# A change to a kernel

A Trainium2 kernel in raw Bass. Each change is traced through the code before it is run; then its result is given, and at the end why.

## The inputs

From the reference program:

~~~python
kernel_name = 'mk_macaron_d2_jaxref_r8_f95d7f'
~~~

The reference program's inputs, by name, type and shape:

~~~text
L0_attn_x: float32 [32, 256, 128]
L0_attn_Wq: float32 [128, 128]
L0_attn_bq: float32 [128]
L0_attn_Wd: float32 [128, 32]
L0_attn_bd: float32 [32]
L0_attn_Wu: float32 [32, 256]
L0_attn_bu: float32 [256]
L0_attn_Wo: float32 [128, 128]
L0_attn_bo: float32 [128]
L0_ffn_weight: float32 [128, 128]
L0_ffn_aux_weight1: float32 [128, 128]
L0_ffn_aux_weight2: float32 [128, 128]
L0_ffn_bias: float32 [128]
L1_attn_Q: float32 [64, 128, 16]
L1_attn_K: float32 [64, 128, 16]
L1_attn_V: float32 [64, 128, 16]
L1_attn_W: float32 [128, 64, 16]
L1_ffn_w_freq_real: float32 [128, 128]
L1_ffn_w_freq_imag: float32 [128, 128]
L1_ffn_bias: float32 [128]
~~~

## The kernel

This version passes the check below. Parts that the changes do not touch are left out, as marked.

~~~python
import concourse.bass as bass
import numpy as np
from concourse import mybir
from contextlib import ExitStack
F32 = mybir.dt.float32
F32R = mybir.dt.float32r
BF16 = mybir.dt.bfloat16
ALU = mybir.AluOpType
ACT = mybir.ActivationFunctionType
AX = mybir.AxisListType
B, T, D = 32, 256, 128
P = 128
TILES = B * T // P
BT = T // P
G = 16
GT = TILES // G
GB = B // G
GW = GT * D
H0, R = 16, 32
E0 = D // H0
H, DQ, DV = 16, 64, 64
PAIRS = H // 2
EPS = 1e-5
Z_EPS = 1e-6
MASKED = -3.0e38
SCORE_SCALE = 1.0 / D
OUT_SCALE = 1.0 / H
LEAD = 5
class Count:
    def __init__(self, i, step=1, base=0):
        self.i, self.step, self.base = i, step, base
    def __add__(self, n):
        return Count(self.i, self.step, self.base + n)
    __radd__ = __add__
    def __sub__(self, n):
        return self + -n
    def __mul__(self, n):
        return Count(self.i, self.step * n, self.base * n)
    __rmul__ = __mul__
def count(n):
    return n.i * n.step + n.base if isinstance(n, Count) else n
def phases(eng, plan, early={}):
    def turn(stages, t):
        for lead, f in stages:
            if 0 <= t + lead < G:
                f(t + lead, (t + lead) % 2)
    last = (G - LEAD) // 2
    before = []
# ... lines 49 to 61 left out
        before = stages
    for t in range(G - LEAD, G):
        turn(before, t)
def batches(eng, batch):
    batch(0, 0, first=True)
    batch(1, 1)
    with eng.bass.Fori(1, B // 2 - 1, engines=[eng.engine], head_slot={eng.engine: 0}) as i:
        for j in range(2):
            batch(Count(i, 2, j), j)
    batch(B - 2, 0)
    batch(B - 1, 1, last=True)
def has_batch(b):
    return isinstance(b, Count) or b < B
def above_0(n):
    return isinstance(n, Count) or n > 0
def build(nc, x, Wq, bq, Wd, bd, Wu, bu, Wo, bo, W1, W2, W3, ffn_bias, Q, K, V, W, w_re, w_im, fft_bias, dft, out):
    ctx = ExitStack()
    with ctx:
        def sb(name, shape, dt=F32):
            return ctx.enter_context(nc.sbuf_tensor(name, shape, dt))
        def sem(name):
            return ctx.enter_context(nc.semaphore(name))
# ... lines 84 to 93 left out
        FFN_B, FFT_B, BO_B, KV_B = 0, D, 2 * D, 3 * D
# ... lines 95 to 114 left out
        pause = sb("pause", [P, 7])
        z_bst = sb("z_bst", [P, BT, 6]); z_mv = sb("z_mv", [P, BT, 2]); z_veps = sb("z_veps", [P, BT])
        z_rstd = sb("z_rstd", [P, BT]); z_xn = sb("z_xn", [P, BT * D]); z_xT = sb("z_xT", [P, T])
        xn = sb("xn", [P, 2, GW])
        xT = sb("xT", [P, 2, GW])
# ... lines 120 to 132 left out
        pT = sb("pT", [P, 2, 2, 3, P])
        vv = space[:, 0:2 * BT * H * DV].rearrange("p (r t n) -> p r t n", r=2, t=BT)
        y_ring = space[:, 2 * BT * H * DV:]
        yT = y_ring.rearrange("p (r a t) -> p r a t", r=2, a=PAIRS)
        ps = ctx.enter_context(nc.psum_tensor("ps", [P, 8, 512], F32))
# ... lines 138 to 151 left out
        s_done = sem("s_done"); max_ready = sem("max_ready"); exp_ready = sem("exp_ready")
        rinv_ready = sem("rinv_ready"); pn_ready = sem("pn_ready"); pt_done = sem("pt_done")
        pTa_ready = sem("pTa_ready"); pTb_ready = sem("pTb_ready")
        pv_done = sem("pv_done"); y_ready = sem("y_ready")
        v_done = sem("v_done"); v_ready = sem("v_ready"); w_done = sem("w_done")
        xhi_ready = sem("xhi_ready"); xlo_ready = sem("xlo_ready")
        z_stats_done = sem("z_stats_done"); z_mv_ready = sem("z_mv_ready"); z_veps_ready = sem("z_veps_ready")
        z_rstd_ready = sem("z_rstd_ready"); z_xn_ready = sem("z_xn_ready"); z_tr_done = sem("z_tr_done")
        z_xT_ready = sem("z_xT_ready"); out_ready = sem("out_ready"); out_done = sem("out_done")
        block = ctx.enter_context(nc.Block())
        FFN_LOADS, SMALL_LOADS, BIAS_LOADS = 3, 9, 4
        X_LOADS = (0, 2, 5, G)
        def xg(g, t=0, n=GT):
            return x_all[:, bass.ds(count(g * GW + t * D), n * D)]
        def xb(b, t=0, n=BT):
            return x_all[:, bass.ds(count(b * (BT * D) + t * D), n * D)]
        LIN_Q, LIN_KV, LIN_C, LIN_N, LIN_O = 1, 2, 4, 5, 7
        kv = ps[:, LIN_KV:LIN_KV + 2, :].rearrange("p b (t n) -> p (b t) n", n=2 * P)
        num_den = ps[:, LIN_N:LIN_N + 2, :].rearrange("p b (t n) -> p (b t) n", n=2 * P)
        BANK_OUT = 5
        def y_turned(g):
            return LIN_O if isinstance(g, int) and g == G - 1 else 0
        V_BANKS, W_BANKS = (4, 7), (0, 6)
        BANK_QK, BANK_S, BANK_X, BANK_T, BANK_Y = 0, 1, 5, 6, 7
        FIRST_V_BANKS = (BANK_X, BANK_T)
        FFN1, LIN, FFN2, SPEC1 = range(4)
        SOFT = 4 * G
        ACT_TILES = {FFN1: 2, LIN: 3, FFN2: 2, SPEC1: 2}
        X_TURN, LN_TURN, W_TURN, V_TURN, Z_TURN = 2, 4, 3, 6, 6
        def pr_of(p):
            return 0 if p % 2 == 0 else 1 + p % PAIRS // 2 % 2
        W_STEPS = ((0, 6), (6, 12), (12, 16))
        QK_SCALES = (SCORE_SCALE, 1.0)
        @block.sync
        def _(sp):
            def tiles_of(a, b0, b1):
                return a[b0:b1].rearrange("b (t p) d -> p (b t) d", p=P)
            for k, w in enumerate((W1, W2, W3)):
                sp.dma_start(w123_s[:, k, :], w).then_inc(in_ffn, 16)
            for loaded, g0, g1 in zip(in_x, X_LOADS, X_LOADS[1:]):
                if g0 == X_LOADS[2]:
                    for dst, src in ((bd_s[:], bd.unsqueeze(1)), (wd_s[:], Wd), (wu_s[:], Wu), (wq_s[:], Wq), (wo_s[:], Wo),
                                     (wre_s[:], w_re), (wim_s[:], w_im), (dft_s[:].rearrange("p a d -> p (a d)"), dft)):
                        sp.dma_start(dst, src).then_inc(in_small, 16)
                sp.dma_start(x_all[:, g0 * GW:g1 * GW].rearrange("p (t d) -> p t d", d=D), tiles_of(x, g0 * GB, g1 * GB)).then_inc(loaded, 16)
            sp.dma_start(q_raw, Q.rearrange("q d h -> q (d h)")).then_inc(in_qk, 16)
            sp.dma_start(k_raw, K.rearrange("q d h -> q (d h)")).then_inc(in_qk, 16)
            sp.dma_start(v_raw, V.rearrange("q d h -> q (d h)")).then_inc(in_vw, 16)
            sp.dma_start(w_raw, W.rearrange("d v h -> d (v h)")).then_inc(in_vw, 16)
            with sp.Fori(0, G) as i:
                g = Count(i)
                sp.wait_ge(out_ready, count(GB * g + GB))
                sp.dma_start(out[bass.ds(count(g * GB), GB)].rearrange("b (t p) d -> p (b t) d", p=P),
                             xg(g).rearrange("p (t d) -> p t d", d=D)).then_inc(out_done, 16)
            sp.wait_ge(out_done, 16 * G)
        @block.gpsimd
        def _(pool):
# ... lines 209 to 215 left out
            nc.gpsimd.memset(vones[:], 1.0)
            pool.wait_ge(pool_step, 3)
            nc.gpsimd.affine_select(out=ident[:], in_=ident[:], compare_op=ALU.not_equal, fill=1.0, base=0,
                                    pattern=[[-1, P]], channel_multiplier=1).then_inc(pool_const, 1)
# ... lines 220 to 222 left out
            nc.gpsimd.affine_select(out=hm, in_=hm, compare_op=ALU.is_ge, fill=0.0, base=0,
                                    pattern=[[0, GB], [-E0, H0], [0, E0]], channel_multiplier=1).then_inc(pool_step, 1)
            pool.wait_ge(pool_step, 4)
            nc.gpsimd.affine_select(out=hm, in_=hm, compare_op=ALU.is_ge, fill=0.0, base=E0 - 1,
                                    pattern=[[0, GB], [E0, H0], [0, E0]], channel_multiplier=-1).then_inc(pool_const, 1)
            POOL0 = 4
            def inv_std(n, j, w):
                pool.wait_ge(mv_ready, count(n + 1))
                if above_0(n - 1):
                    pool.wait_ge(xn_ready, count(n - 1))
                if w == GT and above_0(n - 1):
                    pool.wait_ge(xn_act_ready, count(n - 1))
                if w == GT:
                    nc.gpsimd.tensor_tensor(neg_mean[:, j, :], mv[:, j, :, 0], minus_1[:], ALU.mult).then_inc(neg_mean_ready, 1)
                nc.gpsimd.tensor_tensor(veps[:, j, 0:w], mv[:, j, 0:w, 1], eps_t[:, 0:w], ALU.add).then_inc(pool_step, 1)
                pool.wait_ge(pool_step, count(n + (POOL0 + 1)))
                nc.gpsimd.tensor_tensor(rstd[:, j, 0:w], veps[:, j, 0:w], half_neg[:, 0:w], ALU.pow).then_inc(rstd_ready, 1)
                if w == GT:
                    pool.wait_ge(rstd_ready, count(n + 1))
                    pool.wait_ge(neg_mean_ready, count(n + 1))
                    nc.gpsimd.tensor_tensor(shift[:, j, :], neg_mean[:, j, :], rstd[:, j, :], ALU.mult).then_inc(shift_ready, 1)
            def g_inv_std(phase):
                return lambda g, j: inv_std(g + phase * G, j, GT)
            phases(pool, [[(5, g_inv_std(phase))] for phase in (FFN1, LIN, FFN2, SPEC1)])
            def scale_probs(n, j, buf):
                pool.wait_ge(rinv_ready, count(n + 1))
                r = rinv[:, j, :].rearrange("p (h q) -> p h q", h=2)
                nc.gpsimd.tensor_tensor(pr[:, buf, :, 0, :], pr[:, buf, :, 0, :],
                                        r[:, :, 0:1].to_broadcast([P, 2, P]), ALU.mult)
                nc.gpsimd.tensor_tensor(pr[:, buf, :, 1:3, :].rearrange("p h b k -> p h (b k)"),
                                        pr[:, buf, :, 1:3, :].rearrange("p h b k -> p h (b k)"),
                                        r[:, :, 1:2].to_broadcast([P, 2, 2 * P]), ALU.mult).then_inc(pn_ready, 1)
            pool.wait_ge(in_vw, 32)
            nc.gpsimd.tensor_copy(w_heads.rearrange("d (h v) -> d h v", h=H),
                                  w_raw.rearrange("d (v h) -> d h v", h=H)).then_inc(w_heads_ready, 1)
            def z_inv_std(b):
                pool.wait_ge(z_mv_ready, count(b + 1))
                if above_0(b):
                    pool.wait_ge(z_xn_ready, count(b))
                nc.gpsimd.tensor_tensor(z_veps[:], z_mv[:, :, 1], eps_t[:, 0:BT], ALU.add).then_inc(z_veps_ready, 1)
                pool.wait_ge(z_veps_ready, count(b + 1))
                nc.gpsimd.tensor_tensor(z_rstd[:], z_veps[:], half_neg[:, 0:BT], ALU.pow).then_inc(z_rstd_ready, 1)
            inv_std(SOFT, 0, BT)
            inv_std(SOFT + 1, 1, BT)
            def batch(b, jb, first=False, last=False):
                for p in range(PAIRS):
                    scale_probs(b * PAIRS + p, p % 2, pr_of(p))
                    if p == LN_TURN and has_batch(b + 2):
                        inv_std(b + (SOFT + 2), jb, BT)
                    if p == Z_TURN and not first:
                        z_inv_std(b - 1)
            batches(pool, batch)
            z_inv_std(B - 1)
        @block.vector
        def _(dve):
            nc.vector.memset(bias_bf[:], 0.0)
            nc.vector.memset(kvrow[:], 0.0)
            steps = [0]
            def rowstep(ins):
                steps[0] += 1
                ins.then_inc(su_row, 1)
                dve.wait_ge(su_row, count(steps[0]))
            def split(cur, at, n):
                for part in range(3):
                    piece = bias_bf[32 * part:32 * part + 1, at:at + n]
                    rowstep(nc.vector.tensor_copy(piece, cur))
                    if part < 2:
                        nxt = rest[:, part, 0:n]
                        rowstep(nc.vector.tensor_copy(nxt, piece))
                        rowstep(nc.vector.tensor_tensor(nxt, cur, nxt, ALU.subtract))
                        cur = nxt
            def bias_parts():
                dve.wait_ge(in_bias, 16 * BIAS_LOADS)
                rowstep(nc.vector.tensor_scalar(rows[:, FFT_B:FFT_B + D], rows[:, FFT_B:FFT_B + D], 0.5, None, ALU.mult))
                split(rows[:, 0:3 * D], 0, 3 * D)
                nc.vector.memset(kvrow[:, 0:1], 0.0).then_inc(bias_ready, 1)
            def bias_of_keys_values():
                dve.wait_ge(su_ev, 5)
                nc.vector.tensor_tensor(wkv_lo[:], ps[:, 4, 0:2 * D], wkv_hi[:].bitcast(F32), ALU.subtract)
                nc.vector.tensor_tensor(wq_lo[:], wq_s[:], wq_hi[:].bitcast(F32), ALU.subtract).then_inc(wlin_ready, 1)
                dve.wait_ge(su_pe, 5)
                bu_kv = rows[0:1, KV_B:KV_B + 2 * D].rearrange("p (h s e) -> p s h e", s=2, e=E0)
# ... lines 305 to 322 left out
            def normalise(n, xs, w, j):
                dve.wait_ge(rstd_ready, count(n + 1))
                if above_0(n - 1):
                    dve.wait_ge(tr_done, count(n - 1))
                for t in range(w):
                    last = nc.vector.tensor_scalar(xn[:, j, t * D:(t + 1) * D], xs(t), mv[:, j, t, 0:1],
                                                   rstd[:, j, t:t + 1], ALU.subtract, ALU.mult)
                last.then_inc(xn_ready, 1)
            def g_stats(phase):
                def f(g, j):
                    if phase == FFN1 and isinstance(g, int) and g in X_LOADS:
                        dve.wait_ge(in_x[X_LOADS.index(g)], 16)
                    stats(g + phase * G, lambda t: xg(g, t, 1), GT, j, 0 if phase == FFN1 else g + ((phase - 1) * G + 1))
                return f
            def g_norm(phase):
                return lambda g, j: normalise(g + phase * G, lambda t: xg(g, t, 1), GT - ACT_TILES[phase], j)
            def add_tanh(k):
                def f(g, j):
                    dve.wait_ge(th_ready, count(g + (k * G + 1)))
                    nc.vector.scalar_tensor_tensor(out=xg(g), in0=th[:, j, :], scalar=0.5, in1=xg(g),
                                                   op0=ALU.mult, op1=ALU.add).then_inc(x_ready, 1)
                return f
            def add_bank(done, base, bank):
                def f(g, j):
                    dve.wait_ge(done, count(g + (base + 1)))
                    nc.vector.tensor_tensor(xg(g), ps[:, bank(j), :], xg(g), ALU.add).then_inc(x_ready, 1)
                return f
            def phi_k(g, j):
                dve.wait_ge(v0_ready, count(g + 1))
                if above_0(g):
                    dve.wait_ge(ctx_done, count(g))
                nc.vector.scalar_tensor_tensor(out=phk[:], in0=ek[:], scalar=1.0, in1=kv[:, :, 0:P],
                                               op0=ALU.min, op1=ALU.max).then_inc(phk_ready, 1)
            def phi_q(g, j):
                dve.wait_ge(eq_ready, count(g + 1))
                if above_0(g - 1):
                    dve.wait_ge(nd_done, count(g - 1))
                nc.vector.scalar_tensor_tensor(out=phq[:, j, :], in0=eq[:], scalar=1.0, in1=rq[:],
                                               op0=ALU.min, op1=ALU.add).then_inc(phq_ready, 1)
            def x_lin_low(g, j):
                dve.wait_ge(xT_ready, count(g + (G + 1)))
                if isinstance(g, Count) or g >= 2:
                    dve.wait_ge(q_done, count(g - 1))
                    dve.wait_ge(kv_done, count(g - 1))
                nc.vector.tensor_tensor(xl_lo[:, j, :], ps[:, 0, :], xl_hi[:, j, :].bitcast(F32), ALU.subtract).then_inc(xllo_ready, 1)
            def context_mask(g, j):
                dve.wait_ge(ctx_done, count(g + 1))
                if above_0(g):
                    dve.wait_ge(nd_done, count(g))
                c = ps[:, LIN_C, :].rearrange("p (b n) -> p b n", b=GB)
                nc.vector.tensor_tensor(cbd[:, :, 0:P], c[:, :, 0:P], head_mask[:], ALU.mult)
                nc.vector.tensor_tensor(cbd[:, :, P:], head_mask[:].rearrange("p b (h e) -> p b h e", e=E0)[:, :, :, 0],
                                        c[:, :, P:P + 1].to_broadcast([P, GB, H0]), ALU.mult).then_inc(cbd_ready, 1)
            def z_and_y(g, j):
                dve.wait_ge(nd_done, count(g + 1))
                nc.vector.tensor_scalar(den[:], num_den[:, :, P:P + H0], Z_EPS, None, ALU.add).then_inc(den_ready, 1)
                dve.wait_ge(den_ready, count(g + 1))
                nc.vector.reciprocal(zr[:], den[:]).then_inc(zr_ready, 1)
                dve.wait_ge(zr_ready, count(g + 1))
                if above_0(g):
                    dve.wait_ge(y0t_done, count(g))
                nc.vector.tensor_tensor(y0[:].rearrange("p t (h e) -> p t h e", e=E0),
                                        num_den[:, :, 0:P].rearrange("p t (h e) -> p t h e", e=E0),
                                        zr[:].unsqueeze(3).to_broadcast([P, GT, H0, E0]), ALU.mult).then_inc(y0_ready, 1)
            phases(dve, [[(3, g_norm(FFN1)), (5, g_stats(FFN1)), (0, add_tanh(0))],
                         [(1, context_mask), (1, phi_q), (4, g_norm(LIN)), (5, g_stats(LIN)), (3, x_lin_low), (2, phi_k), (1, z_and_y),
                          (0, add_bank(mm_done, G, lambda j: LIN_O))],
                         [(3, g_norm(FFN2)), (5, g_stats(FFN2)), (0, add_tanh(1))],
                         [(3, g_norm(SPEC1)), (5, g_stats(SPEC1)), (0, add_bank(mm_done, 3 * G, lambda j: BANK_OUT + j))]],
                   early={-2: bias_parts, 1: bias_of_keys_values})
            def ln_soft_stats(b, j):
                stats(b + SOFT, lambda t: xb(b, t, 1), BT, j, 4 * G)
            def ln_soft_norm(b, j):
                normalise(b + SOFT, lambda t: xb(b, t, 1), BT, j)
            def x_low(b, j):
                dve.wait_ge(xhi_ready, count(b + 1))
                nc.vector.tensor_tensor(x_lo[:, j, :], ps[:, BANK_X, 0:T], x_hi[:, j, :].bitcast(F32), ALU.subtract).then_inc(xlo_ready, 1)
            def qk_low(n, j):
                dve.wait_ge(qkhi_ready, count(n + 1))
                if above_0(2 * n - 2):
                    dve.wait_ge(s_done, count(2 * n - 2))
                nc.vector.tensor_tensor(qk_lo[:, j], qk_raw[:, P:] if j == 0 else ps[:, BANK_QK, P:],
                                        qk_hi[:, j].bitcast(F32), ALU.subtract).then_inc(qklo_ready, 1)
            def mask_scores(n, j):
                if above_0(2 * n - 2):
                    dve.wait_ge(exp_ready, count(2 * n - 2))
                for h in range(2):
                    dve.wait_ge(s_done, count(2 * n + (1 + h)))
                    nc.vector.memset(pause[:, 2 * j + h:2 * j + h + 1], 0.0)
                    for qt in range(2):
                        w = (qt + 1) * P
                        o = ps[:, BANK_S + 2 * j + h, qt * P:qt * P + w]
                        last = nc.vector.tensor_tensor_reduce(o, o, mask[:, T - w:T], -1.0, -MASKED, ALU.add, ALU.min,
                                                              neg_max[:, j, 2 * h + qt:2 * h + qt + 1])
                    last.then_inc(max_ready, 1)
            def inv_sum(n, j):
                dve.wait_ge(exp_ready, count(2 * n + 2))
                if above_0(n - 1):
                    dve.wait_ge(pn_ready, count(n - 1))
                nc.vector.reciprocal(rinv[:, j, :], rsum[:, j, :]).then_inc(rinv_ready, 1)
            def probs_T(n, j):
                dve.wait_ge(pt_done, count(n + 1))
                if above_0(n - 1):
                    dve.wait_ge(pv_done, count(n - 1))
                nc.vector.tensor_copy(pT[:, j].rearrange("p h b q -> p (h b q)")[:, 0:512],
                                      ps[:, BANK_T, :]).then_inc(pTa_ready, 1)
            def add_z(b, w_after=None):
                dve.wait_ge(w_done, count(b + 1 if w_after is None else w_after))
                nc.vector.tensor_tensor(xb(b), ps[:, BANK_X, 0:BT * D], xb(b), ALU.add).then_inc(x_ready, 1)
            def add_spectral(b, w_after):
                dve.wait_ge(w_done, count(w_after))
                nc.vector.tensor_tensor(xb(b), ps[:, BANK_X, BT * D:], xb(b), ALU.add).then_inc(out_ready, 1)
            def z_stats(b):
                dve.wait_ge(x_ready, count(b + (SOFT + 1)))
                nc.vector.memset(pause[:, 6:7], 0.0)
                for t in range(BT):
                    last = nc.vector.bn_stats(z_bst[:, t, :], xb(b, t, 1))
                last.then_inc(z_stats_done, 1)
                dve.wait_ge(z_stats_done, count(b + 1))
                nc.vector.memset(pause[:, 5:6], 0.0)
                for t in range(BT):
                    last = nc.vector.bn_aggr(z_mv[:, t, :], z_bst[:, t, :])
                last.then_inc(z_mv_ready, 1)
            def z_norm(b):
                dve.wait_ge(z_rstd_ready, count(b + 1))
                if above_0(b):
                    dve.wait_ge(z_tr_done, count(b))
                for t in range(BT):
                    last = nc.vector.tensor_scalar(z_xn[:, t * D:(t + 1) * D], xb(b, t, 1), z_mv[:, t, 0:1],
                                                   z_rstd[:, t:t + 1], ALU.subtract, ALU.mult)
                last.then_inc(z_xn_ready, 1)
            def qk_weights_low():
                for i in range(4):
                    dve.wait_ge(su_hi, count(i + 1))
                    at = slice(512 * (i % 2), 512 * (i % 2) + 512)
                    nc.vector.scalar_tensor_tensor(out=wqk_lo[:, i // 2, at], in0=ps[:, i, :], scalar=QK_SCALES[i // 2],
                                                   in1=wqk_hi[:, i // 2, at].bitcast(F32),
                                                   op0=ALU.mult, op1=ALU.subtract).then_inc(su_lo, 1)
            def v_low():
                for i in range(2):
                    dve.wait_ge(su_hi, count(4 + i + 1))
                    nc.vector.tensor_tensor(v_lo[:, 512 * i:512 * i + 512], ps[:, V_BANKS[i], :],
                                            v_hi[:, 512 * i:512 * i + 512].bitcast(F32), ALU.subtract).then_inc(su_lo, 1)
            ln_soft_stats(0, 0)
            ln_soft_norm(0, 0)
            ln_soft_stats(1, 1)
            qk_weights_low()
            x_low(0, 0)
            v_low()
            ln_soft_norm(1, 1)
            qk_low(0, 0)
            qk_low(1, 1)
            mask_scores(0, 0)
            mask_scores(1, 1)
            def batch(b, jb, first=False, last=False):
                for p in range(0, PAIRS, 2):
                    n = b * PAIRS + p
                    inv_sum(n, 0)
                    if p == 0 and above_0(b - 1):
                        z_norm(b - 2)
                    if p == LN_TURN and has_batch(b + 2):
                        ln_soft_stats(b + 2, jb)
                    if p == Z_TURN and not first:
                        z_stats(b - 1)
                    if p == X_TURN and not last:
                        x_low(b + 1, 1 - jb)
                    if not (first and p == 0):
                        probs_T(n - 1, 1)
                    if not (last and p == PAIRS - 2):
                        qk_low(n + 2, 0)
                    if p + 1 == LN_TURN + 3 and has_batch(b + 2):
                        ln_soft_norm(b + 2, jb)
                    if not (last and p == PAIRS - 2):
                        qk_low(n + 3, 1)
                    if p + 1 == W_TURN + 2 and not first:
                        add_z(b - 1)
                        if above_0(b - 1):
                            add_spectral(b - 2, b)
                    probs_T(n, 0)
                    inv_sum(n + 1, 1)
                    if not (last and p == PAIRS - 2):
                        mask_scores(n + 2, 0)
                        mask_scores(n + 3, 1)
            batches(dve, batch)
            z_norm(B - 2)
            probs_T(B * PAIRS - 1, 1)
            add_spectral(B - 2, B)
            add_z(B - 1, B + 1)
            z_stats(B - 1)
            z_norm(B - 1)
            add_spectral(B - 1, B + 2)
        @block.scalar
        def _(act):
            for done, dst, src in ((in_bias, rows[:, FFN_B:FFN_B + D], ffn_bias.unsqueeze(0)), (in_small, bq_col[:], bq.unsqueeze(1)),
                                   (in_bias, rows[:, FFT_B:FFT_B + D], fft_bias.unsqueeze(0)),
                                   (in_bias, rows[:, BO_B:BO_B + D], bo.unsqueeze(0)), (in_bias, rows[:, KV_B:KV_B + 2 * D], bu.unsqueeze(0))):
                act.dma_start(dst, src).then_inc(done, 16)
            act.wait_ge(su_pe, 1)
            nc.scalar.copy(wt_s[:, 0:2, :].rearrange("p a d -> p (a d)"), ps[:, 0, 0:2 * D]).then_inc(su_ev, 1)
            act.wait_ge(su_pe, 2)
            nc.scalar.copy(w23[:], ps[:, 2, 0:D]).then_inc(su_ev, 1)
            act.wait_ge(su_pe, 3)
            nc.scalar.copy(wc[:], ps[:, 3, 0:D]).then_inc(su_ev, 1)
            def small_out():
                act.wait_ge(su_pe, 4)
                nc.scalar.copy(wt_s[0:R, 2, :], ps[0:R, 2, 0:D])
                nc.scalar.copy(abT[:, 0, :], ps[:, 3, 0:D])
                nc.scalar.mul(abT[:, 1, :], ps[:, 3, D:2 * D], -1.0).then_inc(su_ev, 1)
                act.wait_ge(su_pe, 5)
                nc.scalar.copy(wkv_hi[:], ps[:, 4, 0:2 * D])
                nc.scalar.copy(wq_hi[:], wq_s[:])
                nc.scalar.mul(circ[:], ps[:, 2, D:2 * D], 0.5 / D).then_inc(su_ev, 1)
            def qk_weights_high():
                for i in range(4):
                    act.wait_ge(su_pe, count(6 + i))
                    nc.scalar.mul(wqk_hi[:, i // 2, 512 * (i % 2):512 * (i % 2) + 512], ps[:, i, :], QK_SCALES[i // 2]).then_inc(su_hi, 1)
            def v_high():
                for i in range(2):
                    act.wait_ge(su_pe, count(10 + i))
                    nc.scalar.copy(v_hi[:, 512 * i:512 * i + 512], ps[:, V_BANKS[i], :]).then_inc(su_hi, 1)
            def w_out():
                for i in range(2):
                    act.wait_ge(su_pe, count(12 + i))
                    nc.scalar.mul(wz[:, 4 * i:4 * i + 4, :].rearrange("p h d -> p (h d)"), ps[:, W_BANKS[i], :], OUT_SCALE).then_inc(su_ev, 1)
            def act_norm(phase):
# ... lines 548 to 572 left out
            def tanh(phase, k):
                def f(g, j):
                    act.wait_ge(mm_done, count(g + (phase * G + 1)))
                    if above_0(g + (phase * G - 1)):
                        act.wait_ge(x_ready, count(g + (phase * G - 1)))
                    nc.scalar.activation(th[:, j, :], ps[:, BANK_OUT + j, :], ACT.Tanh).then_inc(th_ready, 1)
                return f
            def exp_k(g, j):
                act.wait_ge(kv_done, count(g + 1))
                if above_0(g):
                    act.wait_ge(phk_ready, count(g))
                nc.scalar.activation(ek[:], kv[:, :, 0:P], ACT.Exp, bias=-1.0).then_inc(ek_ready, 1)
            def values_lin(g, j):
                if above_0(g):
                    act.wait_ge(ctx_done, count(g))
                nc.scalar.copy(vones[:, :, 0:P], kv[:, :, P:2 * P]).then_inc(v0_ready, 1)
            def exp_q(g, j):
                act.wait_ge(q_done, count(g + 1))
                if above_0(g):
                    act.wait_ge(phq_ready, count(g))
                nc.scalar.activation(eq[:], ps[:, LIN_Q, :], ACT.Exp, bias=bq_col[:])
                nc.scalar.activation(rq[:], ps[:, LIN_Q, :], ACT.Relu, bias=bq_col[:]).then_inc(eq_ready, 1)
            def y0T_out(g, j):
                act.wait_ge(y0t_done, count(g + 1))
                act.wait_ge(mm_done, count(g + G))
                nc.scalar.copy(yT0[:], ps[:, y_turned(g), :]).then_inc(yT0_ready, 1)
            phases(act, [[(2, xT_out(FFN1)), (3, act_norm(FFN1)), (1, tanh(FFN1, 0))],
# ... lines 600 to 602 left out
                   early={0: small_out})
            def x_high(b, j):
                act.wait_ge(tr_done, count(b + (SOFT + 1)))
                if above_0(2 * PAIRS * (b - 1)):
                    act.wait_ge(s_done, count(2 * PAIRS * (b - 1)))
                nc.scalar.copy(x_hi[:, j, :], ps[:, BANK_X, 0:T]).then_inc(xhi_ready, 1)
            def qk_whole(n):
                act.wait_ge(qk_done, count(n + 1))
                if above_0(n - 1):
                    act.wait_ge(qklo_ready, count(n - 1))
                    act.wait_ge(s_done, count(2 * n - 2))
                nc.scalar.copy(qk_raw[:], ps[:, BANK_QK, :]).then_inc(qk_out, 1)
            def qk_high_even(n, evens):
                act.wait_ge(qk_out, count(evens))
                if above_0(2 * n - 2):
                    act.wait_ge(s_done, count(2 * n - 2))
                nc.scalar.copy(qk_hi[:, 0], qk_raw[:, P:]).then_inc(qkhi_ready, 1)
            def qk_high_odd(n):
                act.wait_ge(qk_done, count(n + 1))
                if above_0(2 * n - 2):
                    act.wait_ge(s_done, count(2 * n - 2))
                nc.scalar.copy(qk_odd[:], ps[:, BANK_QK, :].rearrange("p (s k) -> p s k", s=2)[:, :, 0:P])
                nc.scalar.copy(qk_hi[:, 1], ps[:, BANK_QK, P:]).then_inc(qkhi_ready, 1)
            def exp_head(n, j, h, buf):
                act.wait_ge(max_ready, count(2 * n + (1 + h)))
                if h == 0:
                    kept = n - 1 if buf == 0 else n - 3
                    if above_0(kept):
                        act.wait_ge(pt_done, count(kept))
                    if above_0(n - 1):
                        act.wait_ge(rinv_ready, count(n - 1))
                for qt in range(2):
                    w = (qt + 1) * P
                    at = 2 * h + qt
                    dst = pr[:, buf, h, 0, :] if qt == 0 else pr[:, buf, h, 1:3, :].rearrange("p b k -> p (b k)")
                    last = nc.scalar.activation(dst, ps[:, BANK_S + 2 * j + h, qt * P:qt * P + w], ACT.Exp,
                                                bias=neg_max[:, j, at:at + 1], scale=-1.0, accum_out=rsum[:, j, at:at + 1])
                last.then_inc(exp_ready, 1)
            def probs_T(n, j):
                act.wait_ge(pt_done, count(n + 1))
                if above_0(n - 1):
                    act.wait_ge(pv_done, count(n - 1))
                nc.scalar.copy(pT[:, j].rearrange("p h b q -> p (h b q)")[:, 512:768], ps[:, BANK_Y, j * T:(j + 1) * T]).then_inc(pTb_ready, 1)
            def values_out(b, j, c, bank=BANK_X):
                act.wait_ge(v_done, count(4 * b + (c + 1)))
                if c == 0:
                    if above_0(PAIRS * (b - 1)):
                        act.wait_ge(pv_done, count(PAIRS * (b - 1)))
                nc.scalar.copy(vv[:, j, c % 2, 512 * (c // 2):512 * (c // 2) + 512], ps[:, bank, :]).then_inc(v_ready, 1)
            def y_out(b, jb, p, first=False):
                act.wait_ge(pv_done, count(b * PAIRS + p))
                if p == 1 and above_0(b - 1):
                    act.wait_ge(w_done, count(b - 1))
                at = jb * PAIRS + p - 1
                if at > 0:
                    nc.scalar.copy(y_ring[:, (at - 1) * T:(at + 1) * T], ps[:, BANK_Y, :]).then_inc(y_ready, 1)
                else:
                    if not first:
                        nc.scalar.copy(yT[:, 1, PAIRS - 1, :], ps[:, BANK_Y, 0:T])
                    nc.scalar.copy(yT[:, 0, 0, :], ps[:, BANK_Y, T:2 * T]).then_inc(y_ready, 1)
            def last_y_out():
                act.wait_ge(pv_done, B * PAIRS)
                nc.scalar.copy(yT[:, 1, PAIRS - 1, :], ps[:, BANK_Y, 0:T]).then_inc(y_ready, 1)
            def z_xT_out(b, w_after=None):
                act.wait_ge(z_tr_done, count(b + 1))
                if above_0(b):
                    act.wait_ge(w_done, count(b + 1 if w_after is None else w_after))
                nc.scalar.copy(z_xT[:], ps[:, BANK_X, T:2 * T]).then_inc(z_xT_ready, 1)
            qk_weights_high()
            x_high(0, 0)
            v_high()
            w_out()
            qk_whole(0)
            qk_high_even(0, 1)
            for c in range(2):
                values_out(0, 0, c, FIRST_V_BANKS[c])
            qk_high_odd(1)
            exp_head(0, 0, 0, 0)
            exp_head(0, 0, 1, 0)
            def batch(b, jb, first=False, last=False):
                for p in range(0, PAIRS, 2):
                    n = b * PAIRS + p
                    if p > 0:
                        y_out(b, jb, p - 1, first)
                    elif not first:
                        y_out(b - 1, 1 - jb, PAIRS - 1)
                    if not (last and p == PAIRS - 2):
                        qk_whole(n + 2)
                    if p == 0:
                        values_out(b, jb, 2)
                    if p == X_TURN and above_0(b - 1):
                        z_xT_out(b - 2)
                    if p == X_TURN and not last:
                        x_high(b + 1, 1 - jb)
                    if p == V_TURN and not last:
                        values_out(b + 1, 1 - jb, 0)
                    if not (last and p == PAIRS - 2):
                        qk_high_even(n + 2, b * (PAIRS // 2) + (p // 2 + 2))
                    exp_head(n + 1, 1, 0, pr_of(p + 1))
                    if not (first and p == 0):
                        probs_T(n - 1, 1)
                    if not (last and p == PAIRS - 2):
                        qk_high_odd(n + 3)
                    exp_head(n + 1, 1, 1, pr_of(p + 1))
                    if p == 0:
                        values_out(b, jb, 3)
                    if p == V_TURN and not last:
                        values_out(b + 1, 1 - jb, 1)
                    probs_T(n, 0)
                    if not (last and p == PAIRS - 2):
                        exp_head(n + 2, 0, 0, 0)
                        exp_head(n + 2, 0, 1, 0)
            batches(act, batch)
            y_out(B - 1, 1, PAIRS - 1)
            z_xT_out(B - 2)
            probs_T(B * PAIRS - 1, 1)
            last_y_out()
            z_xT_out(B - 1, B + 1)
        @block.tensor
        def _(pe):
            mm, tr = nc.tensor.matmul, nc.tensor.transpose
            wu_kv = wu_s[:].rearrange("r (h s e) -> r s h e", s=2, e=E0)
            pe.wait_ge(pool_const, 3)
            pe.wait_ge(in_ffn, 16 * FFN_LOADS)
            tr(ps[:, 0, 0:D], w123_s[:, 0, :], ident[:])
            tr(ps[:, 0, D:2 * D], w123_s[:, 1, :], ident[:]).then_inc(su_pe, 1)
            pe.wait_ge(su_ev, 1)
            mm(ps[:, 2, 0:D], wt_s[:, 1, :], w123_s[:, 2, :], start=True, stop=True).then_inc(su_pe, 1)
            pe.wait_ge(su_ev, 2)
            mm(ps[:, 3, 0:D], wt_s[:, 0, :], w23[:], start=True, stop=True).then_inc(su_pe, 1)
            pe.wait_ge(su_ev, 3)
# ... lines 734 to 748 left out
            def qk_weights():
                pe.wait_ge(in_qk, 32)
                for i in range(4):
                    raw = (q_raw, k_raw)[i // 2].rearrange("q (d h) -> q h d", h=H)
                    for h in range(H // 2):
                        last = tr(ps[:, i, h * DQ:(h + 1) * DQ], raw[:, (i % 2) * (H // 2) + h, :], ident[0:DQ, 0:DQ])
                    last.then_inc(su_pe, 1)
            def v_weights():
                pe.wait_ge(in_vw, 32)
                v_h = v_raw.rearrange("v (d h) -> v h d", h=H)
                for h in range(H):
                    last = tr(ps[:, V_BANKS[h // 8], (h % 8) * DV:(h % 8 + 1) * DV], v_h[:, h, :], ident[0:DV, 0:DV])
                    if h % 8 == 7:
                        last.then_inc(su_pe, 1)
            def out_weights():
                pe.wait_ge(w_heads_ready, 1)
                pe.wait_ge(su_lo, 1)
                for p in range(PAIRS):
                    last = tr(ps[:, W_BANKS[p // 4], (p % 4) * D:(p % 4 + 1) * D], w_heads[:, p * P:(p + 1) * P], ident[:])
                    if p % 4 == 3:
                        last.then_inc(su_pe, 1)
# ... lines 770 to 792 left out
            def bias_rows(at, n):
                return bias_bf[:, at:at + n].unsqueeze(1).to_broadcast([P, 512 // n, n])
# ... lines 795 to 830 left out
            def queries(g, j):
                if above_0(g):
                    pe.wait_ge(eq_ready, count(g))
                o = ps[:, LIN_Q, :]
                mm(o, wq_hi[:], xl_hi[:, j, :], start=True, stop=False, skip_group_check=True)
                mm(o, wq_hi[:], xl_lo[:, j, :], start=False, stop=False, skip_group_check=True)
                mm(o, wq_lo[:], xl_hi[:, j, :], start=False, stop=True, skip_group_check=True).then_inc(q_done, 1)
# ... lines 838 to 875 left out
            phases(pe, [[(2, transpose(FFN1)), (1, product(FFN1, wc[:], FFN_B, th_ready, 0))],
# ... lines 877 to 880 left out
                   early={0: small_products})
            def x_transpose(b, j):
                pe.wait_ge(xn_ready, count(b + (SOFT + 1)))
                for t in range(BT):
                    last = tr(ps[:, BANK_X, t * P:(t + 1) * P], xn[:, j, t * D:(t + 1) * D], ident[:])
                last.then_inc(tr_done, 1)
            def qk_product(n, p, jb, j):
# ... lines 888 to 909 left out
            def probs_transpose(n, j, buf, y_calls):
                pe.wait_ge(pn_ready, count(n + 1))
                if above_0(n):
                    pe.wait_ge(pTa_ready, count(n))
                for k in range(6):
                    if k == 4 and above_0(n):
                        pe.wait_ge(pTb_ready, count(n))
                        pe.wait_ge(y_ready, count(y_calls))
                    to = ps[:, BANK_T, k * P:(k + 1) * P] if k < 4 else ps[:, BANK_Y, j * T + (k - 4) * P:j * T + (k - 3) * P]
                    last = tr(to, pr[:, buf, k // 3, k % 3, :], ident[:])
                last.then_inc(pt_done, 1)
            def values(b, j, c, bank=BANK_X):
                at = slice(512 * (c // 2), 512 * (c // 2) + 512)
                tok = slice((c % 2) * P, (c % 2 + 1) * P)
                mm(ps[:, bank, :], x_hi[:, j, tok], v_hi[:, at], start=True, stop=False, skip_group_check=True)
                mm(ps[:, bank, :], x_hi[:, j, tok], v_lo[:, at], start=False, stop=False, skip_group_check=True)
                mm(ps[:, bank, :], x_lo[:, j, tok], v_hi[:, at], start=False, stop=True, skip_group_check=True).then_inc(v_done, 1)
            def products(n, p, jb, j, half):
                pe.wait_ge(pTa_ready, count(n + 1))
                pe.wait_ge(pTb_ready, count(n + 1))
                for kt in range(BT):
                    for k in range(2):
                        h = 2 * p + k
                        last = mm(ps[k * DV:(k + 1) * DV, BANK_Y, half * T + kt * P:(half + 1) * T], vv[:, jb, kt, h * DV:(h + 1) * DV],
                                  pT[:, j, k, 0:2, :] if kt == 0 else pT[:, j, k, 2, :], start=(kt == 0), stop=(kt == 1),
                                  skip_group_check=True)
                last.then_inc(pv_done, 1)
            def project_out(b, j, steps, only=False):
                pe.wait_ge(y_ready, count(PAIRS // 2 * (b + 1) + 1))
                for k in range(*steps):
                    t, p = k // PAIRS, k % PAIRS
                    last = mm(ps[:, BANK_X, t * D:(t + 1) * D], yT[:, j, p, t * P:(t + 1) * P], wz[:, p, :],
                              start=(p == 0), stop=(p == PAIRS - 1), skip_group_check=True)
                if (only or not above_0(b)) and steps[1] == BT * PAIRS:
                    last.then_inc(w_done, 1)
            def spectral_transpose(b):
                pe.wait_ge(z_xn_ready, count(b + 1))
                for t in range(BT):
                    last = tr(ps[:, BANK_X, T + t * P:T + (t + 1) * P], z_xn[:, t * D:(t + 1) * D], ident[:])
                last.then_inc(z_tr_done, 1)
            def spectral_product(b):
                o = ps[:, BANK_X, BT * D:]
                mm(o.rearrange("p (t d) -> p t d", d=D), ones_bf[:, 0:P],
                   bias_bf[:, FFT_B:FFT_B + D].unsqueeze(1).to_broadcast([P, BT, D]), start=True, stop=False, skip_group_check=True)
                for t in range(BT):
                    last = mm(o[:, t * D:(t + 1) * D], z_xT[:, t * P:(t + 1) * P], circ[:], start=False, stop=True,
                              skip_group_check=True)
                last.then_inc(w_done, 1)
            qk_weights()
            pe.wait_ge(x_ready, 4 * G)
            x_transpose(0, 0)
            v_weights()
            out_weights()
            pe.wait_ge(su_lo, 4)
            pe.wait_ge(xlo_ready, 1)
            pe.wait_ge(su_ev, 6)
            qk_product(0, 0, 0, 0)
            pe.wait_ge(su_lo, 6)
            values(0, 0, 0)
            pe.wait_ge(su_ev, 7)
            values(0, 0, 1, FIRST_V_BANKS[1])
            pe.wait_ge(qk_out, 1)
            qk_product(1, 1, 0, 1)
            scores(0, 0, 0)
            scores(1, 0, 1)
            def batch(b, jb, first=False, last=False):
                for p in range(PAIRS):
                    n, j = b * PAIRS + p, p % 2
                    if not (last and p >= PAIRS - 2):
                        if p % 2 == 0:
                            pe.wait_ge(qklo_ready, count(n + 2))
                        else:
                            pe.wait_ge(qk_out, count(b * (PAIRS // 2) + (p // 2 + 2)))
                        qk_product(n + 2, (p + 2) % PAIRS, jb if p + 2 < PAIRS else 1 - jb, j)
                    if p < 2:
                        pe.wait_ge(v_ready, count(4 * b + (p + 2)))
                        values(b, jb, p + 2)
                    if p == X_TURN:
                        pe.wait_ge(v_ready, count(4 * (b + 1)))
                        if not last:
                            x_transpose(b + 1, 1 - jb)
                        if above_0(b - 1):
                            spectral_transpose(b - 2)
                    if p == W_TURN and not first:
                        if not last:
                            pe.wait_ge(xlo_ready, count(b + 2))
                        if above_0(b - 1):
                            pe.wait_ge(z_xT_ready, count(b - 1))
                    if W_TURN <= p < W_TURN + len(W_STEPS) and not first:
                        project_out(b - 1, 1 - jb, W_STEPS[p - W_TURN])
                    if p == W_TURN + len(W_STEPS) - 1 and above_0(b - 1):
                        spectral_product(b - 2)
                    if p == V_TURN and not last:
                        pe.wait_ge(xlo_ready, count(b + 2))
                        if not first:
                            pe.wait_ge(x_ready, count(b + SOFT))
                        if above_0(b - 1):
                            pe.wait_ge(out_ready, count(b - 1))
                    if p > V_TURN and not last:
                        pe.wait_ge(v_ready, count(4 * (b + 1) + (p - V_TURN)))
                    if p >= V_TURN and not last:
                        values(b + 1, 1 - jb, p - V_TURN)
                    if not (first and p == 0):
                        probs_transpose(n - 1, 1 - j, pr_of(p - 1), b * (PAIRS // 2) + p // 2)
                    if p % 2 == 1:
                        if not (last and p == PAIRS - 1):
                            scores(n + 1, jb if p + 1 < PAIRS else 1 - jb, 0)
                            scores(n + 2, jb if p + 2 < PAIRS else 1 - jb, 1)
                        pe.wait_ge(pTb_ready, count(n))
                        if p > 1:
                            products(n - 2, p - 2, jb, 1, 0)
                        elif not first:
                            products(n - 2, PAIRS - 1, 1 - jb, 1, 0)
                        products(n - 1, p - 1, jb, 0, 1)
            batches(pe, batch)
            pe.wait_ge(out_ready, B - 2)
            spectral_transpose(B - 2)
            probs_transpose(B * PAIRS - 1, 1, pr_of(PAIRS - 1), B * PAIRS // 2)
            pe.wait_ge(z_xT_ready, B - 1)
            spectral_product(B - 2)
            products(B * PAIRS - 1, PAIRS - 1, 1, 1, 0)
            pe.wait_ge(out_ready, B - 1)
            project_out(B - 1, 1, (0, BT * PAIRS), only=True)
            spectral_transpose(B - 1)
            pe.wait_ge(z_xT_ready, B)
            spectral_product(B - 1)
_INS = ["L0_attn_x", "L0_attn_Wq", "L0_attn_bq", "L0_attn_Wd", "L0_attn_bd", "L0_attn_Wu", "L0_attn_bu",
        "L0_attn_Wo", "L0_attn_bo", "L0_ffn_weight", "L0_ffn_aux_weight1", "L0_ffn_aux_weight2", "L0_ffn_bias",
        "L1_attn_Q", "L1_attn_K", "L1_attn_V", "L1_attn_W", "L1_ffn_w_freq_real", "L1_ffn_w_freq_imag", "L1_ffn_bias"]
def dft_tables():
    a = 2 * np.pi / D * (np.arange(D)[:, None] * np.arange(D)[None, :] % D)
    return np.concatenate([np.cos(a), np.sin(a), -np.sin(a)], axis=1).astype(np.float32)
def kernel(**inputs):
# ... lines 1043 to 1046 left out
    for name in _INS:
        a = np.ascontiguousarray(inputs[name])
        arrays[name] = a
        args.append(nc.dram_tensor(name, a.shape, mybir.dt.from_np(a.dtype), kind="ExternalInput").ap())
    arrays["dft"] = dft_tables()
    args.append(nc.dram_tensor("dft", (D, 3 * D), F32, kind="ExternalInput").ap())
    args.append(nc.dram_tensor("out", (B, T, D), F32, kind="ExternalOutput").ap())
# ... lines 1054 to 1057 left out
~~~

## The check

Each version is built for the chip and then run in the instruction-level simulator with its race detector on. The run must end, and the outputs must be finite and agree with the reference within bounds. A version can fail by a data race, a semaphore race, a deadlock, NaN or inf, wrong values, a read of memory that it has not written, or a refusal by the build. The simulator fills memory that was never written with NaN and refuses most reads of bytes that still belong to an earlier tile.

## Change 1, to the kernel above

~~~diff
--- before.py
+++ after.py
@@ -258,7 +258,7 @@
             def z_inv_std(b):
                 pool.wait_ge(z_mv_ready, count(b + 1))
                 if above_0(b):
-                    pool.wait_ge(z_xn_ready, count(b))
+                    pool.wait_ge(z_xn_ready, count(BT * b))
                 nc.gpsimd.tensor_tensor(z_veps[:], z_mv[:, :, 1], eps_t[:, 0:BT], ALU.add).then_inc(z_veps_ready, 1)
                 pool.wait_ge(z_veps_ready, count(b + 1))
                 nc.gpsimd.tensor_tensor(z_rstd[:], z_veps[:], half_neg[:, 0:BT], ALU.pow).then_inc(z_rstd_ready, 1)
@@ -396,6 +396,8 @@
                 normalise(b + SOFT, lambda t: xb(b, t, 1), BT, j)
             def x_low(b, j):
                 dve.wait_ge(xhi_ready, count(b + 1))
+                if above_0(b - 2):
+                    dve.wait_ge(z_xT_ready, count(b - 2))
                 nc.vector.tensor_tensor(x_lo[:, j, :], ps[:, BANK_X, 0:T], x_hi[:, j, :].bitcast(F32), ALU.subtract).then_inc(xlo_ready, 1)
             def qk_low(n, j):
                 dve.wait_ge(qkhi_ready, count(n + 1))
@@ -426,6 +428,12 @@
                     dve.wait_ge(pv_done, count(n - 1))
                 nc.vector.tensor_copy(pT[:, j].rearrange("p h b q -> p (h b q)")[:, 0:512],
                                       ps[:, BANK_T, :]).then_inc(pTa_ready, 1)
+            def values_copy(b, j, c):
+                dve.wait_ge(v_done, count(4 * b + (c + 1)))
+                if c == 0:
+                    if above_0(PAIRS * (b - 1)):
+                        dve.wait_ge(pv_done, count(PAIRS * (b - 1)))
+                nc.vector.tensor_copy(vv[:, j, c % 2, 512 * (c // 2):512 * (c // 2) + 512], ps[:, BANK_X, :]).then_inc(v_ready, 1)
             def add_z(b, w_after=None):
                 dve.wait_ge(w_done, count(b + 1 if w_after is None else w_after))
                 nc.vector.tensor_tensor(xb(b), ps[:, BANK_X, 0:BT * D], xb(b), ALU.add).then_inc(x_ready, 1)
@@ -443,14 +451,13 @@
                 for t in range(BT):
                     last = nc.vector.bn_aggr(z_mv[:, t, :], z_bst[:, t, :])
                 last.then_inc(z_mv_ready, 1)
-            def z_norm(b):
-                dve.wait_ge(z_rstd_ready, count(b + 1))
-                if above_0(b):
-                    dve.wait_ge(z_tr_done, count(b))
-                for t in range(BT):
-                    last = nc.vector.tensor_scalar(z_xn[:, t * D:(t + 1) * D], xb(b, t, 1), z_mv[:, t, 0:1],
-                                                   z_rstd[:, t:t + 1], ALU.subtract, ALU.mult)
-                last.then_inc(z_xn_ready, 1)
+            def z_norm(b, t):
+                if t == 0:
+                    dve.wait_ge(z_rstd_ready, count(b + 1))
+                    if above_0(b):
+                        dve.wait_ge(z_tr_done, count(b))
+                nc.vector.tensor_scalar(z_xn[:, t * D:(t + 1) * D], xb(b, t, 1), z_mv[:, t, 0:1],
+                                        z_rstd[:, t:t + 1], ALU.subtract, ALU.mult).then_inc(z_xn_ready, 1)
             def qk_weights_low():
                 for i in range(4):
                     dve.wait_ge(su_hi, count(i + 1))
@@ -479,17 +486,23 @@
                     n = b * PAIRS + p
                     inv_sum(n, 0)
                     if p == 0 and above_0(b - 1):
-                        z_norm(b - 2)
+                        z_norm(b - 2, 0)
                     if p == LN_TURN and has_batch(b + 2):
                         ln_soft_stats(b + 2, jb)
                     if p == Z_TURN and not first:
                         z_stats(b - 1)
                     if p == X_TURN and not last:
                         x_low(b + 1, 1 - jb)
+                    if p == 0:
+                        values_copy(b, jb, 2)
+                    if p == V_TURN and not last:
+                        values_copy(b + 1, 1 - jb, 0)
                     if not (first and p == 0):
                         probs_T(n - 1, 1)
                     if not (last and p == PAIRS - 2):
                         qk_low(n + 2, 0)
+                    if p == 0 and above_0(b - 1):
+                        z_norm(b - 2, 1)
                     if p + 1 == LN_TURN + 3 and has_batch(b + 2):
                         ln_soft_norm(b + 2, jb)
                     if not (last and p == PAIRS - 2):
@@ -504,12 +517,14 @@
                         mask_scores(n + 2, 0)
                         mask_scores(n + 3, 1)
             batches(dve, batch)
-            z_norm(B - 2)
+            z_norm(B - 2, 0)
+            z_norm(B - 2, 1)
             probs_T(B * PAIRS - 1, 1)
             add_spectral(B - 2, B)
             add_z(B - 1, B + 1)
             z_stats(B - 1)
-            z_norm(B - 1)
+            z_norm(B - 1, 0)
+            z_norm(B - 1, 1)
             add_spectral(B - 1, B + 2)
         @block.scalar
         def _(act):
@@ -686,16 +701,12 @@
                         y_out(b, jb, p - 1, first)
                     elif not first:
                         y_out(b - 1, 1 - jb, PAIRS - 1)
+                    if p == X_TURN and not last:
+                        x_high(b + 1, 1 - jb)
                     if not (last and p == PAIRS - 2):
                         qk_whole(n + 2)
-                    if p == 0:
-                        values_out(b, jb, 2)
                     if p == X_TURN and above_0(b - 1):
                         z_xT_out(b - 2)
-                    if p == X_TURN and not last:
-                        x_high(b + 1, 1 - jb)
-                    if p == V_TURN and not last:
-                        values_out(b + 1, 1 - jb, 0)
                     if not (last and p == PAIRS - 2):
                         qk_high_even(n + 2, b * (PAIRS // 2) + (p // 2 + 2))
                     exp_head(n + 1, 1, 0, pr_of(p + 1))
@@ -943,7 +954,7 @@
                 if (only or not above_0(b)) and steps[1] == BT * PAIRS:
                     last.then_inc(w_done, 1)
             def spectral_transpose(b):
-                pe.wait_ge(z_xn_ready, count(b + 1))
+                pe.wait_ge(z_xn_ready, count(BT * b + BT))
                 for t in range(BT):
                     last = tr(ps[:, BANK_X, T + t * P:T + (t + 1) * P], z_xn[:, t * D:(t + 1) * D], ident[:])
                 last.then_inc(z_tr_done, 1)
@@ -975,6 +986,12 @@
             def batch(b, jb, first=False, last=False):
                 for p in range(PAIRS):
                     n, j = b * PAIRS + p, p % 2
+                    if p == X_TURN:
+                        pe.wait_ge(v_ready, count(4 * (b + 1)))
+                        if not last:
+                            x_transpose(b + 1, 1 - jb)
+                        if above_0(b - 1):
+                            spectral_transpose(b - 2)
                     if not (last and p >= PAIRS - 2):
                         if p % 2 == 0:
                             pe.wait_ge(qklo_ready, count(n + 2))
@@ -984,12 +1001,6 @@
                     if p < 2:
                         pe.wait_ge(v_ready, count(4 * b + (p + 2)))
                         values(b, jb, p + 2)
-                    if p == X_TURN:
-                        pe.wait_ge(v_ready, count(4 * (b + 1)))
-                        if not last:
-                            x_transpose(b + 1, 1 - jb)
-                        if above_0(b - 1):
-                            spectral_transpose(b - 2)
                     if p == W_TURN and not first:
                         if not last:
                             pe.wait_ge(xlo_ready, count(b + 2))
~~~

### Trace

1. Hunks in order.
- `z_inv_std`: the `z_xn_ready` wait changes from `b` to `BT * b`.
- `x_low`: a new wait on `z_xT_ready` at `b - 2`.
- `values_copy`: new on DVE. It reads `ps[:, BANK_X, :]`, writes `vv`, and increments `v_ready`.
- `z_norm`: split by `t`, one `z_xn_ready` increment per half.
- DVE `batch`: `z_norm` halves at p=0 around `probs_T` and `qk_low`; `values_copy` at p=0 (c=2) and p=6 (c=0). The tail calls both halves.
- ACT `batch`: the c=2 and c=0 `values_out` are removed. `x_high` moves ahead of `qk_whole`, so also ahead of `z_xT_out`.
- `spectral_transpose`: the wait becomes `BT * b + BT`.
- PE `batch`: the X_TURN block (both transposes, bank 5) moves ahead of `qk_product`.

2. `z_xn_ready` counts. BT is 2 and each batch now adds 2.
- For b=0, `spectral_transpose(0)` waits for 2. For b=29 it waits for 60, and the last batch, 31, waits for 64.
- Pool's `z_inv_std(1)` waits for 2, so both reads of `z_rstd` for batch 0 have finished before it is rewritten.
- `BT * b` with a `Count` goes through `__rmul__`, which scales step and base.
- `z_norm(b, 1)` has no wait of its own. It follows `z_norm(b, 0)` on DVE, which already waited on `z_rstd_ready` and `z_tr_done`. The counts agree.

3. Could `v_ready`, now incremented by two engines, be met by the wrong increment?
- In batch b, c=2 is `values(b, jb, 2)` after `v_ready >= 4b+2`, then `v_done` 4b+3, then the DVE copy brings `v_ready` to 4b+3.
- PE at p=1 waits for 4b+3, issues c=3, and ACT's `values_out` brings it to 4b+4.
- At p=6, c=0 of b+1 follows the X_TURN wait on `4 * (b + 1)`. DVE brings it to 4b+5, p=7 waits for exactly that, and ACT brings it to 4b+6.
- In batch 0, c=0 and c=1 are both ACT copies ahead of the loop.
- The first two increments come in order from ACT, and each later one is caused by its predecessor through PE, so no wait has two candidate increments.

4. `values_copy` operands and buffers. DVE may read PSUM, and its single tensor input is in PSUM.
- For `vv` reuse, c=0 waits on `pv_done` at `PAIRS * (b - 1)`. Later chunks on ACT inherit this through `v_ready`, PE and `v_done`.
- For bank 5, PE's next `values` waits for the `v_ready` that the copy raises, so it cannot write under the DVE read.

5. Deadlock on the new orders, middle batch b=2 (n=16).
- PE at p=2 needs `v_ready` 12, raised by ACT's `values_out(b, jb, 3)` in its p=0 trip. It also needs `z_xn_ready` 2 from DVE's p=0 trip.
- DVE's p=0 `values_copy` needs `v_done` 11, which PE issues in its p=0 turn after `v_ready` 10, already reached in batch 1.
- `x_low(3)` needs `z_xT_ready` 1, from ACT's `z_xT_out(0)` after `qk_whole(20)`. That product needs `qklo_ready` 20, reached by DVE's p=0 `qk_low(19)`.
- For b=30, `x_low(31)` waits for 29, and `z_xT_out(28)` gives 29. In batches 0 and 1 the guard `above_0(b - 2)` is false.
- The chain moves.

6. What did the new `x_low` wait replace? ACT formerly ran `z_xT_out` and then `x_high`, so DVE's `x_low` came after both ACT reads of bank 5. Now `z_xT_out` comes after `x_high`, and it could coincide with `x_low`. The line `dve.wait_ge(z_xT_ready, count(b - 2))` orders that pair: for `x_low(3)` it demands `z_xT_out(0)`.

7. The other thing the old ACT order gave: `z_xT_out` begins with `act.wait_ge(z_tr_done, count(b + 1))`, so `x_high` used to start only after `spectral_transpose(b-2)` had finished. Does anything still order `x_high` behind it?
- PE at p=2, b=2 issues `x_transpose(3, 1)` into `ps[:, BANK_X, 0:256]`, with `tr_done` on the last transpose.
- Next comes `spectral_transpose(0)` into `ps[:, BANK_X, T + t * P:...]`, columns 256 to 511. Its only wait is on `z_xn_ready` 2, from DVE.
- ACT's `x_high(3)` waits for `tr_done` at `b + (SOFT + 1)`, raised by `x_transpose(3)` alone, and for `s_done` at `2 * PAIRS * (b - 1)` = 32, reached by scores of earlier batches. It then reads `ps[:, BANK_X, 0:T]`.
- Earlier ACT waits in that trip: `y_out(2, 0, 1)` needs `pv_done` 17, from products issued before X_TURN, and `w_done` 1, from `project_out` in batch 1. None waits on `z_tr_done`.
- `qk_whole(n + 2)` would wait on a `qk_done` that PE issues after both transposes, but it now follows `x_high`.
- In the other direction, PE does not wait on `xhi_ready` before `spectral_transpose`; the `xlo_ready` wait comes at W_TURN.

8. Is this a conflict although the columns differ? BANK_X is bank 5, 2 KiB, and all 128 partitions are touched on both sides. The Trainium skill's PSUM page says that a TensorE write and a ScalarE read in one bank and quadrant collide even at disjoint columns, and that guarding must be by bank rather than address. The window is real: `tr_done` fires with two PE transposes still to run, and ACT is free to begin then.

9. Does the surrounding code rely on sharing a bank in this way? `project_out` withholds its `w_done` until `spectral_product` ends in the steady state, although `add_z` reads only columns 0 to 255. W_TURN waits for both `xlo_ready` and `z_xT_ready` before PE writes bank 5. These lines keep engines apart for the whole bank, so the new pair is an exception.

10. Remaining places. Batches 0 and 1 call no `spectral_transpose`, so the pair first arises at b=2, in the loop, and recurs through b=30. At b=31 `x_high` is not called. The tail's `z_norm` pairs precede `spectral_transpose(30)` and `(31)` with counts 62 and 64. Left-out bodies (`qk_product`, `scores`) do not sit between the two transposes and cannot order this pair.

11. Weighing: counts, `v_ready` and progress all close. The one open fault is the ACT `x_high` read of bank 5 against PE's `spectral_transpose` write of the same bank, unordered from batch 2 on. Data at disjoint columns would otherwise come out right, so the forecast is a reported PSUM bank race.

Verdict before the run: it fails with a data race (chance of passing: 7 in 100).

### Result

The version failed with a data race.

~~~text
PsumBankConflict: PSUM bank conflict (core 0): Activation READ(ps) and the earlier PE WRITE(ps) both use PSUM bank 5, partitions 0-31, and nothing orders them: the earlier instruction is PE instruction #1623 and engine Activation is only synchronized with PE instructions through #1621.
Prior Instruction I-7157 :  PE Matmult out=[dt.float32@ps_set+2944:[[4096, 128], [1, 128]]] in=[dt.float32@ident_set:[[128, 128], [1, 128]], dt.float32@z_xn_set+128:[[256, 128], [1, 128]]] start_tensor_calc=True stop_tensor_calc=True is_transpose=True tile_size=(128, 128) tile_position=(0, 0)  update:S[z_tr_done]++1
Current Instruction I-4622 : ACT TensorCopy wait:S[s_done]>=R[Activation_tmp_4555] out=[dt.float32r@x_hi_set+256:[[512, 128], [1, 256]]] in=[dt.float32@ps_set+2560:[[4096, 128], [1, 256]]]  update:S[xhi_ready]++1
~~~

## Trying a fix

Steps 7 and 8 found this. PE #1623, at `ps` offset 2944 (bank 5, column 384), is the last spectral transpose; ACT, synchronized through #1621, reads offset 2560 into `x_hi` slot 1. `x_high` itself needs the `z_tr_done` wait, keeping its early place.

~~~diff
--- before.py
+++ after.py
@@ -621,4 +621,6 @@
                 if above_0(2 * PAIRS * (b - 1)):
                     act.wait_ge(s_done, count(2 * PAIRS * (b - 1)))
+                if above_0(b - 2):
+                    act.wait_ge(z_tr_done, count(b - 2))
                 nc.scalar.copy(x_hi[:, j, :], ps[:, BANK_X, 0:T]).then_inc(xhi_ready, 1)
             def qk_whole(n):
~~~

`x_high(3)` now waits for `z_tr_done` 1 from `spectral_transpose(0)`, and `x_high(31)` for 29 from `spectral_transpose(28)`; batches 1 and 2 skip the wait. `x_low` follows through `xhi_ready`. The PE block needs `v_ready` and `z_xn_ready` from earlier ACT and DVE turns, so no cycle appears. The remaining risk is a hidden conflict from the moved copies or the left-out `qk_product`; the printed orders look closed. Chance of passing: 88 in 100.

The patched version passed the check.

The run confirms that a `z_tr_done` wait in `x_high` removes the reported conflict and that the orders progress in the simulator; the patched version was not run on a chip. It cures the fault and keeps `x_high` ahead of `qk_whole`. It gives up the copy's freedom to run before or during `spectral_transpose`. Another place is PE: a wait on `xhi_ready` at `b + 2` before `spectral_transpose(b - 2)`, when the batch is not last. That version was not run.

## Why change 1 failed

The rule comes from the Trainium skill's PSUM page: a TensorE write and a ScalarE read of one bank and quadrant must be ordered even at disjoint columns. Before the change, `z_xT_out(b - 2)` ran on ACT ahead of `x_high(b + 1)`, and its wait on `z_tr_done` covered both copies. The change put `x_high` first, and the `tr_done` count that it waits for is reached before the two spectral transposes, so nothing ordered the copy against them. The page records status 1004 and wrong read data, so on a chip the copy could read wrong data when the two accesses overlap.

The trace in hindsight. The forecast before the first run was right. Steps 7 and 8 decided it, and both hold: "raised by `x_transpose(3)` alone", and a conflict on bank 5 despite different columns. Step 10 mentions left-out bodies but rests nothing on them.

To carry over. When a consumer is moved ahead of an instruction whose wait protected it, check that every access by another engine to the same PSUM bank and quadrant is still ordered before it or after it, including accesses to columns that the consumer does not touch.
